# A change to a kernel

A Trainium2 kernel in Tile for eight cores. Each change is traced through the code before it is run; then its result is given, and at the end why.

## The inputs

From the reference program:

~~~python
kernel_name = 'mk_adj_resnorm_d2_adj_r2_e39ee8'
~~~

The reference program's inputs, by name, type and shape, before any split over the cores:

~~~text
x: bfloat16 [4096, 128]
adj: bfloat16 [4096, 4096]
L0_gnn_d_list: bfloat16 [3, 4096]
L0_gnn_weight: bfloat16 [128, 128]
L0_gnn_filt: bfloat16 [3, 4096]
L0_gnn_bias: bfloat16 [128]
L1_gnn_W_in: bfloat16 [128, 128]
L1_gnn_W_out: bfloat16 [128, 128]
~~~

## The kernel

This version passes the check below.

~~~python
import concourse.bass as bass
from concourse import mybir
F32 = mybir.dt.float32
BF = mybir.dt.bfloat16
ACTF = mybir.ActivationFunctionType
ALU = mybir.AluOpType
AX = mybir.AxisListType
GROUPS = [list(range(8))]
EPS = 1e-5
def input_shard_spec():
    return {}
def kernel(tc, ins, outs):
    nc = tc.nc
    x, adj = ins["x"], ins["adj"]
    w0, wi, wo = ins["L0_gnn_weight"], ins["L1_gnn_W_in"], ins["L1_gnn_W_out"]
    dl, fl, bias = ins["L0_gnn_d_list"], ins["L0_gnn_filt"], ins["L0_gnn_bias"]
    out = outs[0]
    adj_own = adj.rearrange("(q c b a e) j -> c q b a e j", q=4, c=8, b=2, a=32, e=2)
    x_own = x.rearrange("(q c b a e) f -> c q a b (e f)", q=4, c=8, b=2, a=32, e=2)
    x_all = x.rearrange("(q w a e) f -> q a w (e f)", q=4, w=16, a=32, e=2)
    dl_own = dl.rearrange("r (q c b a e) -> c q a r b e", q=4, c=8, b=2, a=32, e=2)
    fl_own = fl.rearrange("r (q c b a e) -> c q a r b e", q=4, c=8, b=2, a=32, e=2)
    out_v = out.rearrange("(q c b a e) f -> b q a c (e f)", q=4, c=8, b=2, a=32, e=2)
    with (
        tc.sbuf_pool(name="sb", bufs=1) as sb,
        tc.sbuf_pool(name="tmp", bufs=2) as tmp,
        tc.psum_pool(name="ps1", bufs=2) as ps1,
        tc.psum_pool(name="ps2", bufs=1) as ps2,
        tc.psum_pool(name="ps3", bufs=3) as ps3,
    ):
        L = [sb.tile([128, 4, 1024], BF, name=f"L{k}") for k in range(4)]
        AT = sb.tile([128, 16, 16, 32], F32, name="AT")
        AN = sb.tile([128, 4, 4096], BF, name="AN")
        X = sb.tile([128, 16, 258], BF, name="X")
        XO = sb.tile([128, 4, 128], BF, name="XO")
        Tm = sb.tile([128, 4, 128], BF, name="Tm")
        Tall = sb.tile([128, 8, 4, 128], BF, name="Tall")
        X1b = sb.tile([128, 4, 128], BF, name="X1b")
        X1f = sb.tile([128, 4, 128], F32, name="X1f")
        X1all = sb.tile([128, 8, 4, 128], BF, name="X1all")
        Qp = sb.tile([128, 8, 520], BF, name="Qp")
        Qall = sb.tile([128, 8, 520], BF, name="Qall")
        W0 = sb.tile([128, 128], BF, name="W0")
        WI = sb.tile([128, 128], BF, name="WI")
        WO = sb.tile([128, 128], BF, name="WO")
        BI = sb.tile([128, 128], BF, name="BI")
        D = sb.tile([128, 3, 4], BF, name="D")
        FL = sb.tile([128, 3, 4], BF, name="FL")
        S = sb.tile([128, 4], F32, name="S")
        XB = sb.tile([128, 4, 128], F32, name="XB")
        G = sb.tile([128, 512], BF, name="G")
        P3 = sb.tile([128, 512], BF, name="P3")
        rdeg = sb.tile([128, 4], F32, name="rdeg")
        cdeg = sb.tile([128, 4], F32, name="cdeg")
        degp = sb.tile([128, 32], F32, name="degp")
        Fm = sb.tile([128, 4, 128], BF, name="Fm")
        Fall = sb.tile([128, 8, 4, 128], BF, name="Fall")
        eps = sb.tile([128, 1], F32, name="eps")
        pid_s = nc.sync.partition_id()
        pid_a = nc.scalar.partition_id()
        pid_g = nc.gpsimd.partition_id()
        nc.vector.memset(eps[:], EPS)
        nc.vector.memset(X[:, :, 0:1], 1.0)
        nc.vector.memset(X[:, :, 257:258], 1.0)
        for q in range(4):
            nc.sync.dma_start(
                out=L[0][32 * q : 32 * q + 32, :, :],
                in_=adj_own[bass.ds(pid_s, 1), :, 0, :, 0, 1024 * q : 1024 * q + 1024].rearrange("o q a j -> a (o q) j"),
            )
        for q in range(4):
            nc.scalar.dma_start(out=X[32 * q : 32 * q + 32, :, 1:257], in_=x_all[q])
        for k in range(1, 4):
            eng, pid = (nc.sync, pid_s) if k != 2 else (nc.scalar, pid_a)
            for q in range(4):
                eng.dma_start(
                    out=L[k][32 * q : 32 * q + 32, :, :],
                    in_=adj_own[bass.ds(pid, 1), :, k // 2, :, k % 2, 1024 * q : 1024 * q + 1024].rearrange(
                        "o q a j -> a (o q) j"
                    ),
                )
        nc.gpsimd.dma_start(out=W0[:], in_=w0[:, :])
        nc.gpsimd.dma_start(out=WI[:], in_=wi[:, :])
        nc.gpsimd.dma_start(out=WO[:], in_=wo[:, :])
        nc.gpsimd.dma_start(out=BI[:], in_=bias[:].unsqueeze(0).to_broadcast([128, 128]))
        for q in range(4):
            s = slice(32 * q, 32 * q + 32)
            for r in range(3):
                nc.gpsimd.dma_start(out=D[s, r, :].rearrange("p (b e) -> p b e", b=2), in_=dl_own[bass.ds(pid_g, 1), q, :, r].rearrange("o a b e -> (o a) b e"))
                nc.gpsimd.dma_start(out=FL[s, r, :].rearrange("p (b e) -> p b e", b=2), in_=fl_own[bass.ds(pid_g, 1), q, :, r].rearrange("o a b e -> (o a) b e"))
            nc.gpsimd.dma_start(
                out=XO[s, :, :].rearrange("p (b e) f -> p b (e f)", b=2),
                in_=x_own[bass.ds(pid_g, 1), q].rearrange("o a b f -> (o a) b f"),
            )
        for q in range(4):
            eng, pid = (nc.sync, pid_s) if q % 2 == 0 else (nc.scalar, pid_a)
            for b in range(2):
                eng.dma_start(
                    out=AN[32 * q : 32 * q + 32, 2 * b : 2 * b + 2, :],
                    in_=adj_own[bass.ds(pid, 1), q, b].rearrange("o a e j -> (o a) e j"),
                )
        t3 = tmp.tile([128, 3, 4], F32, name="t3")
        nc.vector.tensor_tensor(out=t3[:], in0=D[:], in1=D[:], op=ALU.mult)
        nc.vector.tensor_tensor(out=t3[:], in0=t3[:], in1=FL[:], op=ALU.mult)
        nc.vector.tensor_reduce(out=S[:], in_=t3[:].rearrange("p r k -> p k r"), axis=AX.X, op=ALU.add)
        nc.vector.tensor_tensor(
            out=XB[:], in0=XO[:], in1=BI[:].unsqueeze(1).to_broadcast([128, 4, 128]), op=ALU.add
        )
        ATb = AT[:].rearrange("p w k c -> p w (k c)").bitcast(BF).rearrange("p w (i e) -> p w e i", e=2)
        def transpose_block(k):
            for q in range(4):
                nc.vector.transpose(
                    out=AT[:, :, 4 * k + q, :],
                    in_=L[k][:, q, :].bitcast(F32).rearrange("p (w a) -> p w a", a=32),
                )
        with tc.collective(
            replica_groups=GROUPS,
            shared_outs=[Tall[:], X1all[:], Qall[:], Fall[:]],
            sems=8,
        ) as cc:
            sems = cc.sems
            for k in range(4):
                transpose_block(k)
                acc = ps1.tile([128, 512], F32, name="acc")
                for w in range(16):
                    for e in range(2):
                        nc.tensor.matmul(
                            acc[:, e : e + 129],
                            lhsT=ATb[:, w, e, 128 * k : 128 * k + 128],
                            rhs=X[:, w, 129 * e : 129 * e + 129],
                            skip_group_check=True,
                            start=(w == 0 and e == 0),
                            stop=(w == 15 and e == 1),
                        )
                nc.scalar.activation(out=Tm[:, k, :], in_=acc[:, 1:129], func=ACTF.Copy, scale=S[:, k : k + 1])
                nc.vector.tensor_reduce(
                    out=rdeg[:, k : k + 1],
                    in_=acc[:, 0:258].rearrange("p (t s) -> p s t", s=129)[:, 0, :],
                    axis=AX.X,
                    op=ALU.add,
                )
                cc.remote_dma_broadcast_einops(
                    Tall[:, :, k, :], Tm[:, k, :], remote_sem=sems[k], repeat="R p f -> S p R f"
                )
                cc.wait_inc(sems[k], 16, acquire=[Tall[:, :, k, :]])
            nc.vector.tensor_reduce(
                out=degp[:].rearrange("p (w e) -> p w e", e=2), in_=ATb, axis=AX.X, op=ALU.add
            )
            nc.vector.tensor_copy(
                out=Qp[:].bitcast(F32)[:, :, 256:260], in_=degp[:].rearrange("p (s k) -> p s k", s=8)
            )
            ups = ps2.tile([128, 512], F32, name="ups")
            n = 0
            for k in range(4):
                for c in range(8):
                    nc.tensor.matmul(
                        ups[:],
                        lhsT=Tall[:, c, k, :],
                        rhs=ATb[:, 2 * c + k // 2, k % 2, :],
                        start=(n == 0),
                        stop=(n == 31),
                    )
                    n += 1
            nc.vector.tensor_copy(out=G[:], in_=ups[:])
            def layernorm(src, dst_b, dst_f):
                st = tmp.tile([128, 6], F32, name="st")
                mv = tmp.tile([128, 2], F32, name="mv")
                sd = tmp.tile([128, 1], F32, name="sd")
                rs = tmp.tile([128, 1], F32, name="rs")
                nc.vector.bn_stats(out=st[:], in_=src)
                nc.vector.bn_aggr(out=mv[:], in_=st[:])
                nc.scalar.activation(out=sd[:], in_=mv[:, 1:2], func=ACTF.Sqrt, bias=eps[:])
                nc.vector.reciprocal(out=rs[:], in_=sd[:])
                nc.vector.tensor_scalar(
                    out=dst_b, in0=src, scalar1=mv[:, 0:1], scalar2=rs[:], op0=ALU.subtract, op1=ALU.mult
                )
                if dst_f is not None:
                    nc.vector.tensor_scalar(
                        out=dst_f, in0=src, scalar1=mv[:, 0:1], scalar2=rs[:], op0=ALU.subtract, op1=ALU.mult
                    )
            zps = ps2.tile([128, 4, 128], F32, name="zps")
            for k in range(4):
                nc.tensor.matmul(
                    zps[:, k, :], lhsT=G[:, 128 * k : 128 * k + 128], rhs=W0[:], start=True, stop=True
                )
            for k in range(4):
                h = tmp.tile([128, 128], F32, name="h")
                nc.vector.tensor_tensor(out=h[:], in0=zps[:, k, :], in1=XB[:, k, :], op=ALU.add)
                layernorm(h[:], X1b[:, k, :], X1f[:, k, :])
            cc.remote_dma_broadcast_einops(X1all[:], X1b[:], remote_sem=sems[4], repeat="R p k f -> S p R k f")
            cc.wait_inc(sems[4], 16, acquire=[X1all[:]])
            for c in range(8):
                qps = ps3.tile([128, 512], F32, name="qps")
                for k in range(4):
                    nc.tensor.matmul(
                        qps[:],
                        lhsT=X1b[:, k, :],
                        rhs=AN[:, k, :].rearrange("p (q c r) -> p c q r", q=4, c=8)[:, c],
                        start=(k == 0),
                        stop=(k == 3),
                    )
                if c % 2 == 0:
                    nc.scalar.copy(out=Qp[:, c, 0:512].rearrange("p (b e q a) -> p b e q a", b=2, e=2, q=4), in_=qps[:].rearrange("p (q b a e) -> p b e q a", q=4, b=2, a=32))
                else:
                    nc.vector.tensor_copy(out=Qp[:, c, 0:512].rearrange("p (b e q a) -> p b e q a", b=2, e=2, q=4), in_=qps[:].rearrange("p (q b a e) -> p b e q a", q=4, b=2, a=32))
            cc.remote_dma_broadcast_einops(Qall[:], Qp[:], remote_sem=sems[5], rearrange="R p S f -> S p R f")
            cc.wait_inc(sems[5], 16, acquire=[Qall[:]])
            pps = ps2.tile([128, 512], F32, name="ups")
            n = 0
            for k in range(4):
                for c in range(8):
                    nc.tensor.matmul(
                        pps[:],
                        lhsT=X1all[:, c, k, :],
                        rhs=ATb[:, 2 * c + k // 2, k % 2, :],
                        start=(n == 0),
                        stop=(n == 31),
                    )
                    n += 1
            nc.scalar.copy(out=P3[:], in_=pps[:])
            nc.vector.tensor_reduce(
                out=cdeg[:], in_=Qall[:].bitcast(F32)[:, :, 256:260].rearrange("p s k -> p k s"), axis=AX.X, op=ALU.add
            )
            for dg in (rdeg, cdeg):
                z = tmp.tile([128, 4], F32, name="z")
                nc.vector.tensor_scalar(out=z[:], in0=dg[:], scalar1=0.0, scalar2=None, op0=ALU.is_le)
                g = tmp.tile([128, 4], F32, name="g")
                nc.vector.tensor_scalar(out=g[:], in0=dg[:], scalar1=0.0, scalar2=None, op0=ALU.is_gt)
                nc.vector.tensor_tensor(out=g[:], in0=g[:], in1=dg[:], op=ALU.mult)
                nc.vector.tensor_tensor(out=g[:], in0=g[:], in1=z[:], op=ALU.add)
                nc.vector.reciprocal(out=dg[:], in_=g[:])
            for k in range(4):
                b, e = k // 2, k % 2
                ops = ps3.tile([128, 2, 128], F32, name="qps")
                qp = ops[:, 0, :]
                for r in range(8):
                    lhs = Qall[:, r, 128 * k : 128 * k + 128]
                    nc.tensor.matmul(qp, lhsT=lhs, rhs=WO[:], start=(r == 0), stop=(r == 7))
                y = tmp.tile([128, 128], F32, name="y")
                nc.vector.scalar_tensor_tensor(
                    out=y[:], in0=qp, scalar=cdeg[:, k : k + 1], in1=X1f[:, k, :], op0=ALU.mult, op1=ALU.add
                )
                ips = ps1.tile([128, 512], F32, name="acc")
                nc.tensor.matmul(
                    ips[:, 0:128], lhsT=P3[:, 128 * k : 128 * k + 128], rhs=WI[:], start=True, stop=True
                )
                nc.vector.scalar_tensor_tensor(
                    out=y[:], in0=ips[:, 0:128], scalar=rdeg[:, k : k + 1], in1=y[:], op0=ALU.mult, op1=ALU.add
                )
                layernorm(y[:], Fm[:, k, :], None)
                if e == 1:
                    sl = slice(2 * b, 2 * b + 2)
                    cc.remote_dma_broadcast_einops(
                        Fall[:, :, sl, :], Fm[:, sl, :], remote_sem=sems[6 + b], repeat="R p k f -> S p R k f"
                    )
                    cc.wait_inc(sems[6 + b], 16, acquire=[Fall[:, :, sl, :]])
                    for q in range(4):
                        (nc.sync if q % 2 else nc.scalar).dma_start(
                            out=out_v[b, q],
                            in_=Fall[32 * q : 32 * q + 32, :, sl, :].rearrange("p c e f -> p c (e f)"),
                        )
~~~

## The check

Each version is built for the chip and then run in the instruction-level simulator with its race detector on. The run must end, and the outputs must be finite and agree with the reference within bounds. A version can fail by a data race, a semaphore race, a deadlock, NaN or inf, wrong values, a read of memory that it has not written, or a refusal by the build. The simulator fills memory that was never written with NaN and refuses most reads of bytes that still belong to an earlier tile. Tile gives a tile its slot at its first write; tiles of one tag take their slots in the order in which the code first writes them, while other ready work may be reordered; a deadlock over slots is found when the kernel is built. The race detector takes semaphore waits and drains, with what follows from them, as order. Queue order serves between TensorE's matmuls and transposes, except in the row-tile case below; on another engine it does not order a compute instruction's write after an earlier compute instruction's read, whatever the distance. It also counts as data races, when nothing orders them, two engines on one PSUM bank and 32-partition quadrant, reads included; two matmuls from different row tiles of one tiling mode into one bank and quadrant; and two Pool instructions in which different Q7 cores both read or both write the same 16 partitions, the cores being counted from each operand's start partition. A wait on an engine's compute instruction covers its earlier compute instructions. Most reads of SBUF or PSUM bytes last written under another tensor's name are refused, padding included.

## Change 1, to the kernel above

~~~diff
--- before.py
+++ after.py
@@ -1,10 +1,12 @@
 import concourse.bass as bass
 from concourse import mybir
+from concourse.masks import make_identity
 F32 = mybir.dt.float32
 BF = mybir.dt.bfloat16
 ACTF = mybir.ActivationFunctionType
 ALU = mybir.AluOpType
 AX = mybir.AxisListType
+ET = mybir.EngineType
 GROUPS = [list(range(8))]
 EPS = 1e-5
 def input_shard_spec():
@@ -18,109 +20,177 @@
     adj_own = adj.rearrange("(q c b a e) j -> c q b a e j", q=4, c=8, b=2, a=32, e=2)
     x_own = x.rearrange("(q c b a e) f -> c q a b (e f)", q=4, c=8, b=2, a=32, e=2)
     x_all = x.rearrange("(q w a e) f -> q a w (e f)", q=4, w=16, a=32, e=2)
-    dl_own = dl.rearrange("r (q c b a e) -> c q a r b e", q=4, c=8, b=2, a=32, e=2)
-    fl_own = fl.rearrange("r (q c b a e) -> c q a r b e", q=4, c=8, b=2, a=32, e=2)
-    out_v = out.rearrange("(q c b a e) f -> b q a c (e f)", q=4, c=8, b=2, a=32, e=2)
+    dl_own = dl.rearrange("r (q c s) -> c (r q) s", q=4, c=8)
+    fl_own = fl.rearrange("r (q c s) -> c (r q) s", q=4, c=8)
+    out_v = out.rearrange("(q c b a e) f -> b e q a c f", q=4, c=8, b=2, a=32, e=2)
     with (
         tc.sbuf_pool(name="sb", bufs=1) as sb,
-        tc.sbuf_pool(name="tmp", bufs=2) as tmp,
-        tc.psum_pool(name="ps1", bufs=2) as ps1,
-        tc.psum_pool(name="ps2", bufs=1) as ps2,
-        tc.psum_pool(name="ps3", bufs=3) as ps3,
+        tc.sbuf_pool(name="tmp", bufs=3) as tmp,
+        tc.psum_pool(name="ps", bufs=1) as ps,
     ):
+        def bank(n, shape=(128, 512), dt=F32):
+            return ps.tile(list(shape), dt, name=f"bank{n}", tag=f"bank{n}")
         L = [sb.tile([128, 4, 1024], BF, name=f"L{k}") for k in range(4)]
         AT = sb.tile([128, 16, 16, 32], F32, name="AT")
         AN = sb.tile([128, 4, 4096], BF, name="AN")
         X = sb.tile([128, 16, 258], BF, name="X")
         XO = sb.tile([128, 4, 128], BF, name="XO")
-        Tm = sb.tile([128, 4, 128], BF, name="Tm")
-        Tall = sb.tile([128, 8, 4, 128], BF, name="Tall")
-        X1b = sb.tile([128, 4, 128], BF, name="X1b")
+        Tm = [sb.tile([128, 128], BF, name=f"Tm{k}") for k in range(4)]
+        Tall = [sb.tile([128, 8, 128], BF, name=f"Tall{k}") for k in range(4)]
+        X1b = sb.tile([128, 4, 130], BF, name="X1b")
         X1f = sb.tile([128, 4, 128], F32, name="X1f")
-        X1all = sb.tile([128, 8, 4, 128], BF, name="X1all")
-        Qp = sb.tile([128, 8, 520], BF, name="Qp")
-        Qall = sb.tile([128, 8, 520], BF, name="Qall")
+        X1T = sb.tile([128, 4, 128], BF, name="X1T")
+        Ym = [sb.tile([128, 2, 128], BF, name=f"Ym{h}") for h in range(2)]
+        Yall = [sb.tile([128, 8, 2, 128], BF, name=f"Yall{h}") for h in range(2)]
+        Qp = [sb.tile([128, 8, 130], BF, name=f"Qp{q}") for q in range(4)]
+        Qall = [sb.tile([128, 8, 130], BF, name=f"Qall{q}") for q in range(4)]
+        QT = sb.tile([128, 4, 4, 32], BF, name="QT")
+        Y1 = sb.tile([128, 4, 128], F32, name="Y1")
         W0 = sb.tile([128, 128], BF, name="W0")
         WI = sb.tile([128, 128], BF, name="WI")
         WO = sb.tile([128, 128], BF, name="WO")
-        BI = sb.tile([128, 128], BF, name="BI")
-        D = sb.tile([128, 3, 4], BF, name="D")
-        FL = sb.tile([128, 3, 4], BF, name="FL")
+        BI = sb.tile([1, 128], BF, name="BI")
+        ones1 = sb.tile([1, 128], BF, name="ones1")
+        ones12 = sb.tile([12, 1], F32, name="ones12")
+        ident = sb.tile([128, 128], BF, name="ident")
+        D = sb.tile([12, 128], BF, name="D")
+        FL = sb.tile([12, 128], BF, name="FL")
+        V = sb.tile([12, 128], F32, name="V")
+        V2 = sb.tile([12, 2, 2, 4, 32], F32, name="V2")
+        M4 = sb.tile([12, 4], F32, name="M4")
         S = sb.tile([128, 4], F32, name="S")
-        XB = sb.tile([128, 4, 128], F32, name="XB")
-        G = sb.tile([128, 512], BF, name="G")
-        P3 = sb.tile([128, 512], BF, name="P3")
+        G = [sb.tile([128, 256], BF, name=f"G{h}") for h in range(2)]
         rdeg = sb.tile([128, 4], F32, name="rdeg")
-        cdeg = sb.tile([128, 4], F32, name="cdeg")
-        degp = sb.tile([128, 32], F32, name="degp")
-        Fm = sb.tile([128, 4, 128], BF, name="Fm")
-        Fall = sb.tile([128, 8, 4, 128], BF, name="Fall")
+        Fm = [sb.tile([128, 128], BF, name=f"Fm{k}") for k in range(4)]
+        Fall = [sb.tile([128, 8, 128], BF, name=f"Fall{k}") for k in range(4)]
         eps = sb.tile([128, 1], F32, name="eps")
-        pid_s = nc.sync.partition_id()
-        pid_a = nc.scalar.partition_id()
-        pid_g = nc.gpsimd.partition_id()
-        nc.vector.memset(eps[:], EPS)
-        nc.vector.memset(X[:, :, 0:1], 1.0)
-        nc.vector.memset(X[:, :, 257:258], 1.0)
-        for q in range(4):
-            nc.sync.dma_start(
-                out=L[0][32 * q : 32 * q + 32, :, :],
-                in_=adj_own[bass.ds(pid_s, 1), :, 0, :, 0, 1024 * q : 1024 * q + 1024].rearrange("o q a j -> a (o q) j"),
+        dmy = sb.tile([128, 1], F32, name="dmy")
+        ATb = AT[:].rearrange("p w k c -> p w (k c)").bitcast(BF).rearrange("p w (i e) -> p w e i", e=2)
+        def recip_deg(dst, deg, n):
+            z = tmp.tile([128, n], F32, name="z")
+            g = tmp.tile([128, n], F32, name="g")
+            nc.vector.tensor_scalar(out=z[:], in0=deg, scalar1=0.0, scalar2=None, op0=ALU.is_le)
+            nc.vector.scalar_tensor_tensor(out=g[:], in0=deg, scalar=0.0, in1=z[:], op0=ALU.max, op1=ALU.add)
+            nc.vector.reciprocal(out=dst, in_=g[:])
+        def normalize_stats(srcs):
+            n = len(srcs)
+            st = tmp.tile([128, n, 6], F32, name="st")
+            mv = tmp.tile([128, n, 2], F32, name="mv")
+            sd = tmp.tile([128, n], F32, name="sd")
+            rs = tmp.tile([128, n], F32, name="rs")
+            for m, src in enumerate(srcs):
+                nc.vector.bn_stats(out=st[:, m, :], in_=src)
+            for m in range(n):
+                nc.vector.bn_aggr(out=mv[:, m, :], in_=st[:, m, :])
+            nc.scalar.activation(out=sd[:], in_=mv[:, :, 1], func=ACTF.Sqrt, bias=eps[:])
+            nc.vector.reciprocal(out=rs[:], in_=sd[:])
+            return mv, rs
+        with (
+            tc.manual_schedule(engines={ET.PE, ET.DVE, ET.Activation, ET.SP, ET.Pool}),
+            tc.collective(
+                replica_groups=GROUPS,
+                shared_outs=[t[:] for t in (*Tall, *Yall, *Qall, *Fall)],
+                sems=14,
+            ) as cc,
+        ):
+            sems = cc.sems
+            n_sent = [0]
+            def send(dst, src, **pattern):
+                sem = sems[n_sent[0]]
+                n_sent[0] += 1
+                inc = cc.remote_dma_broadcast_einops(dst[:], src, remote_sem=sem, **pattern)
+                cc.wait_inc(sem, inc, acquire=[dst[:]])
+            for q in range(4):
+                nc.scalar.dma_start(out=X[32 * q : 32 * q + 32, :, 1:257], in_=x_all[q])
+            pid_s = nc.sync.partition_id()
+            for k in range(4):
+                parts = 2 if k == 3 else 1
+                n = 1024 // parts
+                for j0 in range(0, 1024, n):
+                    for q in range(4):
+                        nc.sync.dma_start(
+                            out=L[k][32 * q : 32 * q + 32, :, j0 : j0 + n],
+                            in_=adj_own[
+                                bass.ds(pid_s, 1), :, k // 2, :, k % 2, 1024 * q + j0 : 1024 * q + j0 + n
+                            ].rearrange("o q a j -> a (o q) j"),
+                        )
+            pid_g = nc.gpsimd.partition_id()
+            nc.gpsimd.dma_start(out=D[:], in_=dl_own[bass.ds(pid_g, 1)].rearrange("o r s -> (o r) s"))
+            nc.gpsimd.dma_start(out=FL[:], in_=fl_own[bass.ds(pid_g, 1)].rearrange("o r s -> (o r) s"))
+            make_identity(nc, ident[:])
+            for q in range(4):
+                nc.gpsimd.dma_start(
+                    out=XO[32 * q : 32 * q + 32, :, :].rearrange("p (b e) f -> p b (e f)", b=2),
+                    in_=x_own[bass.ds(pid_g, 1), q].rearrange("o a b f -> (o a) b f"),
+                )
+            nc.gpsimd.dma_start(out=W0[:], in_=w0[:, :])
+            nc.gpsimd.dma_start(out=BI[:], in_=bias[:].unsqueeze(0))
+            nc.gpsimd.dma_start(out=WI[:], in_=wi[:, :])
+            nc.gpsimd.dma_start(out=WO[:], in_=wo[:, :])
+            for h in range(2):
+                for b in range(2):
+                    for q in range(4):
+                        nc.sync.dma_start(
+                            out=AN[32 * q : 32 * q + 32, 2 * b : 2 * b + 2, 2048 * h : 2048 * h + 2048],
+                            in_=adj_own[bass.ds(pid_s, 1), q, b, :, :, 2048 * h : 2048 * h + 2048].rearrange(
+                                "o a e j -> (o a) e j"
+                            ),
+                        )
+            nc.vector.memset(X[:, :, 0:1], 1.0)
+            nc.vector.memset(X[:, :, 257:258], 1.0)
+            nc.vector.memset(eps[:], EPS)
+            nc.vector.memset(ones1[:], 1.0)
+            nc.vector.memset(ones12[:], 1.0)
+            nc.vector.memset(X1b[:, :, 128:130], 1.0)
+            for q in range(4):
+                nc.vector.memset(Qp[q][:, :, 129:130], 0.0)
+            nc.scalar.activation(out=dmy[:], in_=eps[:], func=ACTF.Sqrt, bias=eps[:])
+            nc.vector.tensor_tensor(out=V[:], in0=D[:], in1=D[:], op=ALU.mult)
+            nc.vector.tensor_tensor(out=V[:], in0=V[:], in1=FL[:], op=ALU.mult)
+            nc.vector.tensor_reduce(
+                out=M4[:], in_=ident[0:12, 0:12].rearrange("p (r q) -> p q r", r=3), axis=AX.X, op=ALU.add
             )
-        for q in range(4):
-            nc.scalar.dma_start(out=X[32 * q : 32 * q + 32, :, 1:257], in_=x_all[q])
-        for k in range(1, 4):
-            eng, pid = (nc.sync, pid_s) if k != 2 else (nc.scalar, pid_a)
             for q in range(4):
-                eng.dma_start(
-                    out=L[k][32 * q : 32 * q + 32, :, :],
-                    in_=adj_own[bass.ds(pid, 1), :, k // 2, :, k % 2, 1024 * q : 1024 * q + 1024].rearrange(
-                        "o q a j -> a (o q) j"
-                    ),
-                )
-        nc.gpsimd.dma_start(out=W0[:], in_=w0[:, :])
-        nc.gpsimd.dma_start(out=WI[:], in_=wi[:, :])
-        nc.gpsimd.dma_start(out=WO[:], in_=wo[:, :])
-        nc.gpsimd.dma_start(out=BI[:], in_=bias[:].unsqueeze(0).to_broadcast([128, 128]))
-        for q in range(4):
-            s = slice(32 * q, 32 * q + 32)
-            for r in range(3):
-                nc.gpsimd.dma_start(out=D[s, r, :].rearrange("p (b e) -> p b e", b=2), in_=dl_own[bass.ds(pid_g, 1), q, :, r].rearrange("o a b e -> (o a) b e"))
-                nc.gpsimd.dma_start(out=FL[s, r, :].rearrange("p (b e) -> p b e", b=2), in_=fl_own[bass.ds(pid_g, 1), q, :, r].rearrange("o a b e -> (o a) b e"))
-            nc.gpsimd.dma_start(
-                out=XO[s, :, :].rearrange("p (b e) f -> p b (e f)", b=2),
-                in_=x_own[bass.ds(pid_g, 1), q].rearrange("o a b f -> (o a) b f"),
-            )
-        for q in range(4):
-            eng, pid = (nc.sync, pid_s) if q % 2 == 0 else (nc.scalar, pid_a)
-            for b in range(2):
-                eng.dma_start(
-                    out=AN[32 * q : 32 * q + 32, 2 * b : 2 * b + 2, :],
-                    in_=adj_own[bass.ds(pid, 1), q, b].rearrange("o a e j -> (o a) e j"),
-                )
-        t3 = tmp.tile([128, 3, 4], F32, name="t3")
-        nc.vector.tensor_tensor(out=t3[:], in0=D[:], in1=D[:], op=ALU.mult)
-        nc.vector.tensor_tensor(out=t3[:], in0=t3[:], in1=FL[:], op=ALU.mult)
-        nc.vector.tensor_reduce(out=S[:], in_=t3[:].rearrange("p r k -> p k r"), axis=AX.X, op=ALU.add)
-        nc.vector.tensor_tensor(
-            out=XB[:], in0=XO[:], in1=BI[:].unsqueeze(1).to_broadcast([128, 4, 128]), op=ALU.add
-        )
-        ATb = AT[:].rearrange("p w k c -> p w (k c)").bitcast(BF).rearrange("p w (i e) -> p w e i", e=2)
-        def transpose_block(k):
-            for q in range(4):
-                nc.vector.transpose(
-                    out=AT[:, :, 4 * k + q, :],
-                    in_=L[k][:, q, :].bitcast(F32).rearrange("p (w a) -> p w a", a=32),
-                )
-        with tc.collective(
-            replica_groups=GROUPS,
-            shared_outs=[Tall[:], X1all[:], Qall[:], Fall[:]],
-            sems=8,
-        ) as cc:
-            sems = cc.sems
-            for k in range(4):
-                transpose_block(k)
-                acc = ps1.tile([128, 512], F32, name="acc")
+                nc.vector.tensor_scalar(
+                    out=V2[:, :, :, q, :],
+                    in0=V[:].rearrange("p (b a e) -> p b e a", b=2, e=2),
+                    scalar1=M4[:, q : q + 1],
+                    scalar2=None,
+                    op0=ALU.mult,
+                )
+            sps = bank(3, (128, 4))
+            for k in range(4):
+                nc.tensor.matmul(
+                    sps[:, k : k + 1],
+                    lhsT=V2[:, k // 2, k % 2].rearrange("p q a -> p (q a)"),
+                    rhs=ones12[:],
+                    start=True,
+                    stop=True,
+                )
+            nc.vector.tensor_copy(out=S[:], in_=sps[:])
+            ups = [bank(2, (128, 256)), bank(4, (128, 256))]
+            n_mm = [0, 0]
+            def pass2(k, lo, hi):
+                h = lo // 256
+                for c in range(8):
+                    nc.tensor.matmul(
+                        ups[h][:, lo - 256 * h : hi - 256 * h],
+                        lhsT=Tall[k][:, c, :],
+                        rhs=ATb[:, 2 * c + k // 2, k % 2, lo:hi],
+                        start=(n_mm[h] == 0),
+                        stop=(k == 3 and c == 7),
+                        skip_group_check=True,
+                    )
+                    n_mm[h] += 1
+            for k in range(4):
+                for wq in range(4):
+                    nc.vector.transpose(
+                        out=AT[:, 4 * wq : 4 * wq + 4, 4 * k : 4 * k + 4, :].rearrange("p w k c -> p k w c"),
+                        in_=L[k][:, :, 256 * wq : 256 * wq + 256]
+                        .bitcast(F32)
+                        .rearrange("p q (w a) -> p q w a", a=32),
+                    )
+                acc = bank(k % 2)
                 for w in range(16):
                     for e in range(2):
                         nc.tensor.matmul(
@@ -131,130 +201,191 @@
                             start=(w == 0 and e == 0),
                             stop=(w == 15 and e == 1),
                         )
-                nc.scalar.activation(out=Tm[:, k, :], in_=acc[:, 1:129], func=ACTF.Copy, scale=S[:, k : k + 1])
+                nc.scalar.activation(out=Tm[k][:], in_=acc[:, 1:129], func=ACTF.Copy, scale=S[:, k : k + 1])
+                send(Tall[k], Tm[k][:], repeat="R p f -> S p R f")
+                dg = tmp.tile([128, 1], F32, name="dg")
                 nc.vector.tensor_reduce(
-                    out=rdeg[:, k : k + 1],
+                    out=dg[:],
                     in_=acc[:, 0:258].rearrange("p (t s) -> p s t", s=129)[:, 0, :],
                     axis=AX.X,
                     op=ALU.add,
                 )
-                cc.remote_dma_broadcast_einops(
-                    Tall[:, :, k, :], Tm[:, k, :], remote_sem=sems[k], repeat="R p f -> S p R f"
-                )
-                cc.wait_inc(sems[k], 16, acquire=[Tall[:, :, k, :]])
-            nc.vector.tensor_reduce(
-                out=degp[:].rearrange("p (w e) -> p w e", e=2), in_=ATb, axis=AX.X, op=ALU.add
-            )
-            nc.vector.tensor_copy(
-                out=Qp[:].bitcast(F32)[:, :, 256:260], in_=degp[:].rearrange("p (s k) -> p s k", s=8)
-            )
-            ups = ps2.tile([128, 512], F32, name="ups")
-            n = 0
-            for k in range(4):
-                for c in range(8):
-                    nc.tensor.matmul(
-                        ups[:],
-                        lhsT=Tall[:, c, k, :],
-                        rhs=ATb[:, 2 * c + k // 2, k % 2, :],
-                        start=(n == 0),
-                        stop=(n == 31),
-                    )
-                    n += 1
-            nc.vector.tensor_copy(out=G[:], in_=ups[:])
-            def layernorm(src, dst_b, dst_f):
-                st = tmp.tile([128, 6], F32, name="st")
-                mv = tmp.tile([128, 2], F32, name="mv")
-                sd = tmp.tile([128, 1], F32, name="sd")
-                rs = tmp.tile([128, 1], F32, name="rs")
-                nc.vector.bn_stats(out=st[:], in_=src)
-                nc.vector.bn_aggr(out=mv[:], in_=st[:])
-                nc.scalar.activation(out=sd[:], in_=mv[:, 1:2], func=ACTF.Sqrt, bias=eps[:])
-                nc.vector.reciprocal(out=rs[:], in_=sd[:])
-                nc.vector.tensor_scalar(
-                    out=dst_b, in0=src, scalar1=mv[:, 0:1], scalar2=rs[:], op0=ALU.subtract, op1=ALU.mult
-                )
-                if dst_f is not None:
+                recip_deg(rdeg[:, k : k + 1], dg[:], 1)
+                if k == 1:
+                    pass2(0, 0, 256)
+                elif k == 2:
+                    pass2(1, 0, 256)
+                    pass2(0, 256, 384)
+                    pass2(1, 256, 384)
+                elif k == 3:
+                    pass2(0, 384, 512)
+                    pass2(1, 384, 512)
+                    pass2(2, 0, 256)
+                    pass2(2, 256, 512)
+            zps = [bank(3, (128, 2, 128)), bank(5, (128, 2, 128))]
+            for h in range(2):
+                nc.tensor.matmul(
+                    zps[h][:].rearrange("p k f -> p (k f)"),
+                    lhsT=ident[:],
+                    rhs=XO[:, 2 * h : 2 * h + 2, :].rearrange("p k f -> p (k f)"),
+                    start=True,
+                    stop=False,
+                    skip_group_check=True,
+                )
+                for m in range(2):
+                    nc.tensor.matmul(
+                        zps[h][:, m, :], lhsT=ones1[:], rhs=BI[:], start=False, stop=False, skip_group_check=True
+                    )
+            for h in range(2):
+                pass2(3, 256 * h, 256 * h + 256)
+            for h in range(2):
+                nc.scalar.copy(out=G[h][:], in_=ups[h][:])
+                for m in range(2):
+                    nc.tensor.matmul(
+                        zps[h][:, m, :],
+                        lhsT=G[h][:, 128 * m : 128 * m + 128],
+                        rhs=W0[:],
+                        start=False,
+                        stop=True,
+                        skip_group_check=True,
+                    )
+            def p3out_bank(n):
+                return bank(n, (128, 3, 129))
+            def p3out(tile, q, c0, k, start):
+                for c in range(c0, min(c0 + 3, 8)):
+                    nc.tensor.matmul(
+                        tile[:, c - c0, :],
+                        lhsT=AN[:, k, 1024 * q + 128 * c : 1024 * q + 128 * c + 128],
+                        rhs=X1b[:, k, 0:129],
+                        start=start and c == c0,
+                        stop=(k == 3),
+                        skip_group_check=True,
+                    )
+            def p3out_evac(tile, q, c0, eng):
+                n = min(3, 8 - c0)
+                if eng is nc.scalar:
+                    nc.scalar.copy(out=Qp[q][:, c0 : c0 + n, 0:129], in_=tile[:, 0:n, :])
+                else:
+                    nc.vector.tensor_copy(out=Qp[q][:, c0 : c0 + n, 0:129], in_=tile[:, 0:n, :])
+            h0 = {}
+            tps = {}
+            for h in range(2):
+                mv, rs = normalize_stats([zps[h][:, m, :] for m in range(2)])
+                nmr = tmp.tile([128, 2], F32, name="nmr")
+                for m in range(2):
                     nc.vector.tensor_scalar(
-                        out=dst_f, in0=src, scalar1=mv[:, 0:1], scalar2=rs[:], op0=ALU.subtract, op1=ALU.mult
-                    )
-            zps = ps2.tile([128, 4, 128], F32, name="zps")
-            for k in range(4):
-                nc.tensor.matmul(
-                    zps[:, k, :], lhsT=G[:, 128 * k : 128 * k + 128], rhs=W0[:], start=True, stop=True
-                )
-            for k in range(4):
-                h = tmp.tile([128, 128], F32, name="h")
-                nc.vector.tensor_tensor(out=h[:], in0=zps[:, k, :], in1=XB[:, k, :], op=ALU.add)
-                layernorm(h[:], X1b[:, k, :], X1f[:, k, :])
-            cc.remote_dma_broadcast_einops(X1all[:], X1b[:], remote_sem=sems[4], repeat="R p k f -> S p R k f")
-            cc.wait_inc(sems[4], 16, acquire=[X1all[:]])
-            for c in range(8):
-                qps = ps3.tile([128, 512], F32, name="qps")
-                for k in range(4):
-                    nc.tensor.matmul(
-                        qps[:],
-                        lhsT=X1b[:, k, :],
-                        rhs=AN[:, k, :].rearrange("p (q c r) -> p c q r", q=4, c=8)[:, c],
-                        start=(k == 0),
-                        stop=(k == 3),
-                    )
-                if c % 2 == 0:
-                    nc.scalar.copy(out=Qp[:, c, 0:512].rearrange("p (b e q a) -> p b e q a", b=2, e=2, q=4), in_=qps[:].rearrange("p (q b a e) -> p b e q a", q=4, b=2, a=32))
-                else:
-                    nc.vector.tensor_copy(out=Qp[:, c, 0:512].rearrange("p (b e q a) -> p b e q a", b=2, e=2, q=4), in_=qps[:].rearrange("p (q b a e) -> p b e q a", q=4, b=2, a=32))
-            cc.remote_dma_broadcast_einops(Qall[:], Qp[:], remote_sem=sems[5], rearrange="R p S f -> S p R f")
-            cc.wait_inc(sems[5], 16, acquire=[Qall[:]])
-            pps = ps2.tile([128, 512], F32, name="ups")
-            n = 0
-            for k in range(4):
-                for c in range(8):
-                    nc.tensor.matmul(
-                        pps[:],
-                        lhsT=X1all[:, c, k, :],
-                        rhs=ATb[:, 2 * c + k // 2, k % 2, :],
-                        start=(n == 0),
-                        stop=(n == 31),
-                    )
-                    n += 1
-            nc.scalar.copy(out=P3[:], in_=pps[:])
-            nc.vector.tensor_reduce(
-                out=cdeg[:], in_=Qall[:].bitcast(F32)[:, :, 256:260].rearrange("p s k -> p k s"), axis=AX.X, op=ALU.add
-            )
-            for dg in (rdeg, cdeg):
-                z = tmp.tile([128, 4], F32, name="z")
-                nc.vector.tensor_scalar(out=z[:], in0=dg[:], scalar1=0.0, scalar2=None, op0=ALU.is_le)
-                g = tmp.tile([128, 4], F32, name="g")
-                nc.vector.tensor_scalar(out=g[:], in0=dg[:], scalar1=0.0, scalar2=None, op0=ALU.is_gt)
-                nc.vector.tensor_tensor(out=g[:], in0=g[:], in1=dg[:], op=ALU.mult)
-                nc.vector.tensor_tensor(out=g[:], in0=g[:], in1=z[:], op=ALU.add)
-                nc.vector.reciprocal(out=dg[:], in_=g[:])
-            for k in range(4):
-                b, e = k // 2, k % 2
-                ops = ps3.tile([128, 2, 128], F32, name="qps")
-                qp = ops[:, 0, :]
-                for r in range(8):
-                    lhs = Qall[:, r, 128 * k : 128 * k + 128]
-                    nc.tensor.matmul(qp, lhsT=lhs, rhs=WO[:], start=(r == 0), stop=(r == 7))
+                        out=X1b[:, 2 * h + m, 0:128],
+                        in0=zps[h][:, m, :],
+                        scalar1=mv[:, m, 0:1],
+                        scalar2=rs[:, m : m + 1],
+                        op0=ALU.subtract,
+                        op1=ALU.mult,
+                    )
+                nc.vector.scalar_tensor_tensor(
+                    out=nmr[:], in0=mv[:, :, 0], scalar=-1.0, in1=rs[:], op0=ALU.mult, op1=ALU.mult
+                )
+                for m in range(2):
+                    nc.scalar.activation(
+                        out=X1f[:, 2 * h + m, :],
+                        in_=zps[h][:, m, :],
+                        func=ACTF.Identity,
+                        scale=rs[:, m : m + 1],
+                        bias=nmr[:, m : m + 1],
+                    )
+                if h == 0:
+                    for i, (q, c0) in enumerate((q, c0) for q in range(2) for c0 in (0, 3, 6)):
+                        h0[q, c0] = p3out_bank((6, 7, 0, 1, 2, 4)[i])
+                for k in (2 * h, 2 * h + 1):
+                    for (q, c0), t in h0.items():
+                        p3out(t, q, c0, k, start=(k == 0))
+                tp = bank(3 + 2 * h, (128, 2, 128), BF)
+                for m in range(2):
+                    nc.tensor.transpose(tp[:, m, :], X1b[:, 2 * h + m, 0:128], ident[:])
+                nc.scalar.copy(out=X1T[:, 2 * h : 2 * h + 2, :], in_=tp[:])
+                yp = bank(3 + 2 * h, (128, 2, 128))
+                for m in range(2):
+                    nc.tensor.matmul(yp[:, m, :], lhsT=X1T[:, 2 * h + m, :], rhs=WI[:], start=True, stop=True)
+                nc.scalar.copy(out=Ym[h][:], in_=yp[:])
+                send(Yall[h], Ym[h][:], repeat="R p k f -> S p R k f")
+            for q in range(2):
+                for c0 in (0, 3, 6):
+                    p3out_evac(h0[q, c0], q, c0, nc.vector if c0 == 3 else nc.scalar)
+                send(Qall[q], Qp[q][:], rearrange="R p S f -> S p R f")
+            for q in range(2, 4):
+                for i, c0 in enumerate((0, 3, 6)):
+                    t = p3out_bank((6, 7, 0, 1, 2, 4)[3 * (q - 2) + i])
+                    for k in range(4):
+                        p3out(t, q, c0, k, start=(k == 0))
+                    p3out_evac(t, q, c0, nc.vector if c0 == 3 else nc.scalar)
+                send(Qall[q], Qp[q][:], rearrange="R p S f -> S p R f")
+            accs = {}
+            def p3in(k):
+                accs[k] = bank((3, 5, 6, 7)[k], (128, 128))
+                n = 0
+                for k2 in range(4):
+                    for c in range(8):
+                        nc.tensor.matmul(
+                            accs[k][:],
+                            lhsT=ATb[:, 2 * c + k2 // 2, k2 % 2, 128 * k : 128 * k + 128],
+                            rhs=Yall[k2 // 2][:, c, k2 % 2, :],
+                            start=(n == 0),
+                            stop=(n == 31),
+                        )
+                        n += 1
+            def qsum(q):
+                qs = tmp.tile([128, 129], F32, name="qs")
+                qn = tmp.tile([128, 128], BF, name="qn")
+                rc = tmp.tile([128, 1], F32, name="rc")
+                nc.vector.tensor_reduce(
+                    out=qs[:], in_=Qall[q][:, :, 0:129].rearrange("p r f -> p f r"), axis=AX.X, op=ALU.add
+                )
+                recip_deg(rc[:], qs[:, 128:129], 1)
+                nc.vector.tensor_scalar(out=qn[:], in0=qs[:, 0:128], scalar1=rc[:], scalar2=None, op0=ALU.mult)
+                return qn
+            def qtrans(q, qn):
+                tq = bank((0, 1, 2, 4)[q], (128, 128), BF)
+                nc.tensor.transpose(tq[:], qn[:], ident[:])
+                nc.scalar.copy(
+                    out=QT[:, :, q, :].rearrange("f (b e) a -> f b e a", b=2),
+                    in_=tq[:].rearrange("f (b a e) -> f b e a", b=2, e=2),
+                )
+            p3in(0)
+            p3in(1)
+            qn = [qsum(q) for q in range(2)]
+            for q in range(2):
+                qtrans(q, qn[q])
+            p3in(2)
+            qn += [qsum(q) for q in range(2, 4)]
+            for q in range(2, 4):
+                qtrans(q, qn[q])
+            for h in range(2):
+                op = bank(0 + h, (128, 2, 128))
+                for m in range(2):
+                    k = 2 * h + m
+                    nc.tensor.matmul(
+                        op[:, m, :], lhsT=QT[:, k].rearrange("f q a -> f (q a)"), rhs=WO[:], start=True, stop=True
+                    )
+                nc.vector.tensor_tensor(
+                    out=Y1[:, 2 * h : 2 * h + 2, :], in0=op[:], in1=X1f[:, 2 * h : 2 * h + 2, :], op=ALU.add
+                )
+            p3in(3)
+            for k in range(4):
                 y = tmp.tile([128, 128], F32, name="y")
                 nc.vector.scalar_tensor_tensor(
-                    out=y[:], in0=qp, scalar=cdeg[:, k : k + 1], in1=X1f[:, k, :], op0=ALU.mult, op1=ALU.add
-                )
-                ips = ps1.tile([128, 512], F32, name="acc")
-                nc.tensor.matmul(
-                    ips[:, 0:128], lhsT=P3[:, 128 * k : 128 * k + 128], rhs=WI[:], start=True, stop=True
-                )
-                nc.vector.scalar_tensor_tensor(
-                    out=y[:], in0=ips[:, 0:128], scalar=rdeg[:, k : k + 1], in1=y[:], op0=ALU.mult, op1=ALU.add
-                )
-                layernorm(y[:], Fm[:, k, :], None)
-                if e == 1:
-                    sl = slice(2 * b, 2 * b + 2)
-                    cc.remote_dma_broadcast_einops(
-                        Fall[:, :, sl, :], Fm[:, sl, :], remote_sem=sems[6 + b], repeat="R p k f -> S p R k f"
-                    )
-                    cc.wait_inc(sems[6 + b], 16, acquire=[Fall[:, :, sl, :]])
-                    for q in range(4):
-                        (nc.sync if q % 2 else nc.scalar).dma_start(
-                            out=out_v[b, q],
-                            in_=Fall[32 * q : 32 * q + 32, :, sl, :].rearrange("p c e f -> p c (e f)"),
-                        )
+                    out=y[:], in0=accs[k][:], scalar=rdeg[:, k : k + 1], in1=Y1[:, k, :], op0=ALU.mult, op1=ALU.add
+                )
+                mv, rs = normalize_stats([y[:]])
+                nc.vector.tensor_scalar(
+                    out=Fm[k][:],
+                    in0=y[:],
+                    scalar1=mv[:, 0, 0:1],
+                    scalar2=rs[:],
+                    op0=ALU.subtract,
+                    op1=ALU.mult,
+                )
+                send(Fall[k], Fm[k][:], repeat="R p f -> S p R f")
+            for k in range(4):
+                for q in range(4):
+                    (nc.sync if q % 2 else nc.scalar).dma_start(
+                        out=out_v[k // 2, k % 2, q], in_=Fall[k][32 * q : 32 * q + 32, :, :]
+                    )
~~~

### Trace

1. The diff in order.
   - Header: adds `make_identity`, `ET`.
   - Views: `dl_own`/`fl_own` become `c (r q) s`; `out_v` is split by `b e`.
   - Pools: `tmp` goes to bufs=3; one PSUM pool uses tags `bank0`..`bank7`.
   - Tiles: Tm, Tall, Fm, Fall per k; Ym, Yall, G per h; Qp, Qall per q; new X1T, QT, Y1, V, V2, M4, ident, ones.
   - Scheduling: five engines in `tc.manual_schedule`; `send` uses 14 semaphores and the returned `inc`.
   - Loads: moved into the collective; the filter S comes from a K=12 matmul.
   - k loop: transposes split by `wq`; `pass2` interleaved into banks 2 and 4.
   - zps: accumulates X, bias and G·W0 in banks 3 and 5.
   - p3out, evacuation, transposes, p3in, qsum, final norm and stores are rewritten.

2. Space. Tags 0 to 7 at one bank each make 8 banks. The largest tile, (128,3,129) F32, is 1548 bytes, under 2048. SBUF: L 32 KiB, AT 32, AN 32, X about 8, Tall, Yall, Fall, Qp and Qall about 8 each, the rest small. The total is near 155 KiB, well below about 208.

3. Do the sends fit the semaphores? Tall 4, Yall 2, Qall 4, Fall 4 make 14, and `sems=14`. `n_sent` steps 0..13, so no semaphore is reused. Each wait uses the `inc` its own send returned, on its own dst. The 14 shared_outs are the same tiles.

4. The filter. `dl` has 4096 nodes; r has stride 4096 and q 1024, so (r q) merges into 12 rows of 128. Row p = 4r+q. `M4[p,q]` sums `ident[p, 4r+q]` over r, giving 1 where p%4 == q. `V2[:, :, :, q, :]` writes all four q blocks before the matmul, with (b a e) read as b e a. Column k of sps is the sum over r for partition 32q+a, which is the old S. Four `start=True` matmuls share bank 3, but each is a finished group; the Trainium skill's PSUM page says `first_mm` clears bits, not data. Closed.

5. Transposes. For wq=0 the input is L[k][:, :, 0:256], 128 fp32 columns as (w=4, a=32), shape p q w a; the output AT[:, 0:4, 4k:4k+4, :] is viewed as p k w c. Block (q, w) goes to AT[w, 4k+q], as before. wq=3 covers w 12..15. Partition plus three free dims fits the 4-D layout.

6. Does `pass2` read AT columns not yet written, or lose a sum?
   - k=1 runs (0, 0:256), needing AT blocks 0 and 1: written.
   - k=2 runs (1, 0:256), then (0, 256:384) and (1, 256:384), needing block 2: written.
   - k=3 runs (0) and (1) on 384:512, then all of 2; `pass2(3)` follows.

   In ups[1] only the first matmul starts, on columns 0:128; it clears the whole bank's bits. Columns 128:256 then overwrite on c=0 and add from c=1. Each Tall[k] meets all 512 columns once.

7. zps. The ident matmul starts over all 256 columns; bias and G·W0 then add with start False on both m halves. Is K=1 against K=128 in one bank a row-tile conflict? The bias matmuls both sit on row 0; the other operand uses the full array, another tiling mode, while the check names different row tiles of one mode. BI and ones1 are written on one partition before use. Closed.

8. Bank handover.
   - Bank 3: sps (copied to S), zps[0] (read by bn_stats, X1b, X1f), tp, yp, accs[0]. Each reader precedes the next first write in code.
   - Bank 5 follows the same pattern.
   - Banks 2 and 4: ups, copied to G, then h0 tiles (1,3) and (1,6), q=3 tiles, tq.
   - Banks 0 and 1: acc, h0, q=2/3 tiles, tq, op.
   - Banks 6 and 7: h0, the q=2 tiles, accs[2] and accs[3].

   Could in-order PE wait on itself? The q=2 tile in bank 6 waits for `p3out_evac(h0[0,0])`, whose matmuls are earlier. accs[2] waits for a q=2 evacuation, also earlier. op in bank 0 waits for the QT copy of tq[0]. Every edge points backward.

9. p3out. The h=0 trips give k=0,1 and h=1 gives k=2,3. Start is set only at k=0 and c=c0; the other c columns find cleared bits and overwrite, then add. c0=6 writes two slots and evacuates two. AN has p=(q a), index 2b+e, matching X1b's k. Output row is (b a e) in core c, column 128 the partial column degree. X1b[:, :, 128:130] is memset; Qp column 129 is memset; 0:129 is filled for c=0..7. Sent bytes are all written.

10. qsum and QT. The sum over r goes to F32; the degree from column 128 gives `max(deg,0) + (deg<=0)`, as the old formula. The transpose goes bf16 to bf16; the copy sends (b a e) to k=(b e), q, a. All four q blocks are filled before op. Partial degrees are now rounded to bf16: that is at most about 0.2 percent relative, a scaling already comparable to other bf16 rounding here. The `qn` ring of 3 wraps at q=3 onto q=0, whose transpose is earlier in PE order.

11. p3in. lhsT ATb[:, 2c+k2//2, k2%2, 128k:+128] contracts neighbours (q a) of core c, block k2, against Yall[k2//2][:, c, k2%2]. (A·X1)·WI becomes A·(X1·WI), which is equal by associativity. rdeg[k] is written in the k loop.

12. Engine and PSUM rules. `tensor_tensor` of op with X1f and the final `scalar_tensor_tensor` each take one PSUM tensor input. Pool touches only ident, DMAs and sends. PSUM writes from ACT or DVE are none. Do ACT and DVE readings of zps or acc collide? Both use the same tile through Tile's same-bank tracking, which serializes them; manual order keeps dependencies tracked.

13. Cross-engine deadlock. DVE at k=2 waits for acc, which PE reaches after pass2(0), needing every core's Tall[0], sent by ACT and the issuer earlier. All cores run the same order. Where `wait_inc` sits is not printed; no printed line forms a cycle with any placement that follows code order.

14. Output. out_v[b,e,q] is a c f, and Fall[k][32q:+32] is [32, 8, 128], each node stored once.

15. Weighing. Values, starts, writers and bank order close. The riskiest access is ups[1] columns 128:256 written without start, closed by `start=(n_mm[h] == 0)` clearing the whole bank first. What remains is builder behaviour around manual scheduling and sends. The forecast is a pass.

Verdict before the run: it passes the check (chance of passing: 77 in 100).

### Result

The version passed the check.

## Why change 1 passed

A near version read memory that it had not written, or went out of bounds:

~~~text
concourse.bass_interp.WorkerFailure: Worker process crashed during simulation: 1 (exit code 1), 2 (exit code 1), 3 (exit code 1), 4 (exit code 1), 5 (exit code 1), 6 (exit code 1), 7 (exit code 1), 8 (exit code 1)
Worker 1 raised RuntimeError: Attempt to read data for sbuf tensor Qp0_126 (id: 29) accessed memory that's partially uninitialized
(The other workers' errors are in this exception's `raised`, and on stderr.)
~~~

From that version to this one:

~~~diff
--- before.py
+++ after.py
@@ -143,4 +143,6 @@
             nc.vector.memset(ones12[:], 1.0)
             nc.vector.memset(X1b[:, :, 128:130], 1.0)
+            for q in range(4):
+                nc.vector.memset(Qp[q][:, :, 129:130], 0.0)
             nc.scalar.activation(out=dmy[:], in_=eps[:], func=ACTF.Sqrt, bias=eps[:])
             nc.vector.tensor_tensor(out=V[:], in0=D[:], in1=D[:], op=ALU.mult)
~~~

The easiest place to break is the pad column of the sent tile. `Qp` is declared `[128, 8, 130]`, but both branches of `p3out_evac` write only `0:129`: 128 values and the degree. The send takes the whole tile, `send(Qall[q], Qp[q][:], rearrange="R p S f -> S p R f")`, and a broadcast with `rearrange=` is a push out of the sender's own source, so column 129 of each of the 8 slices is read although `qsum` later uses only `[:, :, 0:129]`.

In this version `nc.vector.memset(Qp[q][:, :, 129:130], 0.0)`, run for q = 0..3, writes exactly that column on all 128 partitions. Together with the evacuations `c0` = 0, 3, 6 (slices 0-2, 3-5, 6-7) it covers all 130 columns of all 8 slices.

The near version differs only by that two-line loop. Its message names `Qp0`, the first such tile sent, as "partially uninitialized", which fits the missing column 129. The deciding rule comes from the check: a version can fail by a read of memory that it has not written, even where nothing consumes the value.

The sent source of the old kernel was also filled: `Qp` had 520 columns, 512 from the copies and the last 8 through the `256:260` float view.

The trace in hindsight. The forecast was right. Step 9 decided it: it set the memset of column 129 beside the evacuated `0:129` and concluded "Sent bytes are all written"; that memset is what the near version lacks.

Step 2 is false in its counts. The largest PSUM tile is not (128,3,129): `acc = bank(k % 2)` takes the default shape (128, 512) in F32, which is 2048 bytes and fills a bank exactly. The declared SBUF tiles add up to about 165 KiB, not 155. Its conclusion stands, since every tile still fits one bank and SBUF stays below about 208 KiB. 

Step 7's reading of the K=1 and K=128 matmuls as different tiling modes, step 12's reliance on tracked dependencies under `tc.manual_schedule`, and step 13's placement of `wait_inc` rested on unprinted behaviour. By default `cc.wait_inc` executes nothing and holds no engine: this core's later reads and writes of its acquire buffers wait for the count. The pass shows the check found no race or deadlock there; it settles nothing about the chip (not run).

To carry over. When a change gives a sent tile a pad column and the send takes the whole tile, check that some line writes the pad on every slice before the send, even if the receiver never uses it.
